# A change to a kernel

A Trainium2 kernel in raw Bass. Each change is traced through the code before it is run; then its result is given, and at the end why.

## The inputs

From the reference program:

~~~python
kernel_name = 'mk_conv_attn_hybrid_d2_conv_nchw256_a6ef21'
~~~

The reference program's inputs, by name, type and shape:

~~~text
x: float32 [4, 256, 64, 64]
L0_conv_Wq: float32 [256, 256]
L0_conv_bq: float32 [256]
L0_conv_Wk: float32 [256, 256]
L0_conv_bk: float32 [256]
L0_conv_Wv: float32 [256, 256]
L0_conv_bv: float32 [256]
L0_conv_Wo: float32 [256, 256]
L0_conv_bo: float32 [256]
L1_attn_Wp: float32 [128, 256]
L1_attn_bp: float32 [128]
L1_attn_Wg: float32 [1, 128]
L1_ffn_router_w: float32 [8, 256]
L1_ffn_w1: float32 [8, 256, 256]
L1_ffn_b1: float32 [8, 256]
L1_ffn_w2: float32 [8, 256, 256]
L1_ffn_b2: float32 [8, 256]
~~~

## The kernel

This version passes the check below. Parts that the changes do not touch are left out, as marked.

~~~python
import concourse.bass as bass
from concourse import mybir
from contextlib import ExitStack
LAG = {"N": -2, "A": -1, "V": -1, "B": 0, "C": 1, "D": 2, "E": 3, "S": 3}
EVERY = {}
def stage_runs(stage, at, blocks):
    return 0 <= at < blocks and at % EVERY.get(stage, 1) == 0
def stage_count(stage, at, blocks):
    return -(-min(max(at, 0), blocks) // EVERY.get(stage, 1))
class Iteration:
    def __init__(self, base, off, blocks):
        self.base, self.off, self.blocks = base, off, blocks
    def runs(self, stage):
        if self.base is not None:
            return True
        return stage_runs(stage, self.off - LAG[stage], self.blocks)
    def block(self, stage):
        at = self.off - LAG[stage]
        return at if self.base is None else self.base * 2 + at
    def pair(self, stage, back=0):
        at = (self.off - LAG[stage] - back) // 2
        return at if self.base is None else self.base + at
    def parity(self, stage):
        return (self.off - LAG[stage]) % 2
    def before(self):
        return Iteration(self.base, self.off - 1, self.blocks)
# ... lines 27 to 30 left out
        self.sem, self.order = sem, order.split()
    def count(self, it, event):
        n = 0
        for e in self.order:
            n += 1 if it.runs(e[0]) else 0
            if e == event:
                break
        else:
            raise KeyError(event)
        slope = 0
        for e in self.order:
            lag = LAG[e[0]]
            if it.base is None:
                n += stage_count(e[0], it.off - lag, it.blocks)
            else:
                n += it.off - lag
                slope += 2
        return n if it.base is None else it.base * slope + n
    def wait(self, eng, it, event):
        if it.runs(event[0]):
            eng.wait_ge(self.sem, self.count(it, event))
# ... lines 52 to 55 left out
def hybrid(nc, x, wqT, wkT, wvT, wo, bq, bk, bv, bo, wpT, bp, wg, rwT, w1, b1, w2, b2, out):
# ... lines 57 to 64 left out
    P = 128
    NI, C, H, W = x.shape
    CC = C // P
# ... lines 68 to 70 left out
    BT = ROWS * W
    KT = BT // P
    IB = H // ROWS
# ... lines 74 to 79 left out
    A = wpT.shape[1]
    E = rwT.shape[1]
    WIN = 64
    SCALE = float(C) ** -0.5
    EPS, TOKEN_EPS = 1e-5, 1e-5
    FAR = 1e30
    CAP = NT + BT
    NJ = 2 * NT // BT + E - 1
    SPARE = NJ - 2 * NT // BT
    ROOM = E * CAP + SPARE * BT
# ... lines 90 to 92 left out
    with ctx:
        def sb(name, shape, dt=f32):
            return ctx.enter_context(nc.sbuf_tensor(name, shape, dt))
        def sem(name):
            return ctx.enter_context(nc.semaphore(name))
        def sig(name, order):
            return Signal(sem(name), order)
# ... lines 100 to 103 left out
        ident = sb("ident", [P, P])
        group = sb("group", [P, P])
        onesb = sb("onesb", [P, P], bf16)
        earlier = sb("earlier", [P, P], bf16)
        far2 = sb("far2", [P, NBR])
        edge = sb("edge", [P, 1])
# ... lines 110 to 124 stand in the diff
        g1 = sb("g1", [P, CC])
        g2 = sb("g2", [P, CC])
        g3 = sb("g3", [P, CC])
# ... lines 128 to 134 left out
        XROWS = 3
# ... lines 136 to 141 left out
        m_bank = [ctx.enter_context(nc.psum_tensor(f"m_bank{i}", [P, 512], f32)) for i in range(4)]
        s_bank = [ctx.enter_context(nc.psum_tensor(f"s_bank{i}", [P, 512], f32)) for i in range(2)]
        t_bank = ctx.enter_context(nc.psum_tensor("t_bank", [P, 512], f32))
        o_bank = ctx.enter_context(nc.psum_tensor("o_bank", [P, 512], f32))
        last_blocks = ExitStack()
        def kb(name, shape, dt=f32):
            return last_blocks.enter_context(nc.sbuf_tensor(name, shape, dt))
        WHOLE = 8
        REST = NJ - WHOLE
# ... lines 151 to 158 stand in the diff
        less = kb("less", [P, KT])
        more = kb("more", [P, KT])
        spread = kb("spread", [P, 2, KT])
        besti = kb("besti", [P, KT, 8], u32)
# ... lines 163 to 170 left out
        count = kb("count", [P, E])
# ... lines 172 to 180 left out
        def tb(name, shape, dt=f32):
            return tokens_only.enter_context(nc.sbuf_tensor(name, shape, dt))
# ... lines 183 to 189 left out
        def pb(name, shape, dt=f32):
            return prep.enter_context(nc.sbuf_tensor(name, shape, dt))
        ones = pb("ones", [P, P])
# ... lines 193 to 197 left out
        wq_s = pb("wq_s", [P, CC, C])
        wk_s = pb("wk_s", [P, CC, C])
        wv_s = pb("wv_s", [P, CC, C])
        wo_s = pb("wo_s", [P, CC, C])
        bq_s = pb("bq_s", [P, CC, 1])
        bk_s = pb("bk_s", [P, CC, 1])
# ... lines 204 to 209 stand in the diff
        x_in = [sem(f"x_in{i}") for i in range(XROWS)]
        w_experts = sem("w_experts")
# ... lines 212 to 218 left out
        scale_step = sem("scale_step")
        g_sum = sem("g_sum")
# ... lines 221 to 226 stand in the diff
            for at, n, r in ((W, BT, row * ROWS), (0, W, (row * ROWS + H - 1) % H),
                             (W + BT, W, (row * ROWS + ROWS) % H)):
                src = xv[:, :, bass.ds(img, 1), bass.ds(r * W, n)]
                eng.dma_start(raw[:, slot, :, at:at + n], src).then_inc(x_in[slot], 16)
# ... lines 231 to 234 left out
        def block_means(eng, img):
            for c in range(CC):
                last = eng.bn_aggr(mv[:, c, :], stats[:, c, img * IB:(img + 1) * IB, :].rearrange("p a b -> p (a b)"))
            last.then_inc(scale_step, 1)
            eng.wait_ge(scale_step, img * 10 + 1)
# ... lines 240 to 251 stand in the diff
            eng.tensor_tensor(g3[:, :], g2[:, :], mv[:, :, 1], ALU.add).then_inc(scale_step, 1)
# ... lines 253 to 259 stand in the diff
            eng.tensor_tensor(g[:, :], g[:, :], halves[:, 0, 0:CC], ALU.pow).then_inc(roots, 1)
        def channel_variance(eng, img):
            eng.wait_ge(roots, img * 2 + 1)
            eng.tensor_tensor(g3[:, :], g2[:, :], g2[:, :], ALU.mult).then_inc(scale_step, 1)
            eng.wait_ge(scale_step, img * 10 + 7)
            eng.tensor_tensor(g3[:, :], g3[:, :], mv[:, :, 1], ALU.mult).then_inc(scale_step, 1)
            eng.wait_ge(scale_step, img * 10 + 8)
            eng.tensor_scalar(g3[:, :], g3[:, :], EPS, None, ALU.add).then_inc(scale_step, 1)
        def image_scales(eng, img):
            eng.wait_ge(roots, img * 2 + 2)
            eng.tensor_tensor(s_all[:, :, img], g3[:, :], g2[:, :], ALU.mult).then_inc(scale_step, 1)
            eng.wait_ge(scale_step, img * 10 + 10)
# ... lines 272 to 275 left out
            eng.sem_inc(left[part], 1)
# ... lines 277 to 288 stand in the diff
            load_rows(eng, 0)
# ... lines 290 to 420 left out
        def prologue_vector(eng):
# ... lines 422 to 424 left out
            eng.wait_ge(w_in, 16 * 12)
            eng.tensor_copy(bqb[:, :, :], bq_s[:, :, :].broadcast_to([P, CC, P])).then_inc(dve_const, 1)
# ... lines 427 to 432 stand in the diff
            eng.tensor_reduce(edge[:, :], far[:, :, 0:PW:PW - 1], AX.XY, ALU.min)
            eng.tensor_scalar(base[:, 0, :], base0[:, 0, :], float(CAP), None, ALU.mult)
# ... lines 435 to 453 left out
        def lb(name, shape, dt=f32):
            return loop1.enter_context(nc.sbuf_tensor(name, shape, dt))
# ... lines 456 to 464 left out
        at = lb("at", [P, 2, 2, P])
        xt = lb("xt", [P, KT, C])
        lowest = lb("lowest", [P, KT])
# ... lines 468 to 485 stand in the diff
        hops = normed[:, 1, 0:WHOLE * E].rearrange("p (a b) -> p a b", b=E)
# ... lines 487 to 491 left out
        split = sem("split")
# ... lines 493 to 496 left out
        blanked = sem("blanked")
# ... lines 498 to 507 stand in the diff
        s_full = [sig(f"s_full{i}", f"BS{i} BS{i + 2}") for i in range(2)]
        s_taken = [sig(f"s_taken{i}", f"BS{i} BS{i + 2}") for i in range(2)]
        tiles = lambda s: " ".join(f"{s}{k}" for k in range(KT))
        at_full = sig("at_full", tiles("BAT"))
        at_taken = sig("at_taken", tiles("BAT"))
        o_full = sig("o_full", tiles("BAV"))
        t_ready = sig("t_ready", tiles("Bt"))
# ... lines 515 to 532 stand in the diff
        halo_ready = sig("halo_ready", "Nhalo")
        xb_ready = sig("xb_ready", "Axb")
        scattered = [sem(f"scattered{i}") for i in range(2)]
        cleared = sem("cleared")
        def alone(eng, *waits):
            for s, v in waits:
                eng.wait_ge(s, v)
            eng.sem_inc(passed, 1)
# ... lines 541 to 550 left out
        def image_of(it, back):
            at_ = it.off + back
            return at_ // IB if at_ % IB == 0 and 0 < at_ // IB < NI else None
        def column(ap, at):
            return ap[:, at:at + 1] if isinstance(at, int) else ap[:, bass.ds(at, 1)]
        flat = "p a b -> p (a b)"
# ... lines 557 to 575 left out
        def fill_tail(eng, e):
            row = eng.value_load(tail_i[0:1, e:e + 1], min_val=0, max_val=E * CAP)
# ... lines 578 to 616 left out
        def token_loop_tensor(eng):
# ... lines 618 to 620 left out
            def begin(it, job):
                taken[bank_of[job]].wait_before(eng, it, job)
                return m_bank[bank_of[job]]
            def end(last, job):
                last.then_inc(full[bank_of[job]].sem, 1)
            def moved(it, job):
                taken[bank_of[job]].wait(eng, it, job)
# ... lines 628 to 632 left out
            def logits(it, k):
# ... lines 634 to 638 left out
                bank = s_bank[k % 2]
# ... lines 640 to 642 left out
            def attend(it, k):
                par = it.parity("B")
# ... lines 645 to 650 left out
            def weigh(it, k):
                par = it.parity("B")
# ... lines 653 to 663 left out
            def transposed(it, job, src, k0, per_tile):
                bank = begin(it, job)
                for k in (k0, k0 + 1):
                    for c in range(CC):
                        col = (k - k0) * C + c * P if per_tile else c * 2 * P + (k - k0) * P
                        last = eng.transpose(bank[:, col:col + P], src(k, c), ident[:, :])
                end(last, job)
            def values(it, j):
                par, job = it.parity("A"), "VV0" if j == 0 else f"AV{j}"
                if j <= 1:
                    band_ready.wait(eng, it.before(), "Nbl")
                bank = begin(it, job)
                end(exact(bank[:, 0:C + 2], lambda h, c: band[:, par, h, c, j * P:(j + 1) * P],
                          lambda h, c: wvo2[:, h, c, :]), job)
            def queries(it, co):
                par = it.parity("A")
                if co == 0:
                    band_ready.wait(eng, it.before(), "Nbl")
                bank = begin(it, f"AR{co}")
                end(exact(bank[:, :], lambda h, c: wqk2[:, h, c, co * P:(co + 1) * P],
                          lambda h, c: band[:, par, h, c, W:W + BT]), f"AR{co}")
            def window(it, k):
                par, job = it.parity("C"), f"Cwin{k}"
                wx_ready.wait(eng, it, f"Cwx{k}")
# ... lines 688 to 727 stand in the diff
                eng.matmul(bank[:, 0:E], earlier[:, :], chosen[:, 0, :], start=True, stop=True)
                for j in range(KT):
                    last = eng.matmul(bank[:, (j + 1) * E:(KT + 1) * E].rearrange("p (k e) -> p k e", e=E), onesb[:, :],
# ... lines 731 to 733 left out
                end(last, "Epos")
            def x_turned(it, k0):
                xb_ready.wait(eng, it.before(), "Axb")
# ... lines 737 to 750 stand in the diff
                    for j in range(0 if it.runs("V") else 1, 2):
# ... lines 752 to 765 left out
                if b:
                    attend(it, 1)
# ... lines 768 to 800 stand in the diff
                    attend(it, 3)
                if c:
                    window(it, 3)
# ... lines 804 to 809 left out
        def token_loop_scalar(eng):
# ... lines 811 to 813 left out
            def take(it, job, out_, in_=None, func=ACT.Copy, **k):
                i = bank_of[job]
                full[i].wait(eng, it, job)
                src = m_bank[i][:, 0:out_.free_size()] if in_ is None else in_
                eng.activation(out_, src, func, **k).then_inc(taken[i].sem, 1)
# ... lines 819 to 822 left out
            def expo(it, k):
                s_taken[k % 2].wait(eng, it, f"BS{k}")
                eng.activation(ex[:, k % 2, :], sm[:, k % 2, :], ACT.Exp,
                               bias=lowest[:, k:k + 1], scale=-1.0,
                               accum_out=den[:, k:k + 1]).then_inc(exp_ready.sem, 1)
# ... lines 828 to 831 left out
            def pair_of(dst, k0):
                return dst[:, :, k0 * P:(k0 + 2) * P]
            def bank2(job):
                return m_bank[bank_of[job]][:, :].rearrange("p (a b) -> p a b", a=CC)
            def x_taken(it, k0):
                t_ready.wait(eng, it.before(), f"Bt{k0 + 1}")
                take(it, "BX01" if k0 == 0 else "BX23", xt[:, k0:k0 + 2, :].rearrange(flat))
            def value_taken(it, j):
                take(it, "VV0" if j == 0 else f"AV{j}", vv[:, value_slot(it.block("A"), j), :])
# ... lines 841 to 849 stand in the diff
            def gated_rows(it):
# ... lines 851 to 859 stand in the diff
                eng.wait_ge(x_in[slot], blk // XROWS * 48 + 48)
                if blk % IB == 0:
                    eng.wait_ge(scaled_images, img + 1)
                band_ready.wait(eng, it.before(), "Nbl")
                for cc in range(CC):
                    last = eng.activation(
                        normed[:, cc, W:W + BT], raw[:, slot, cc, W:W + BT], ACT.Identity,
                        bias=b_all[:, cc, img:img + 1], scale=s_all[:, cc, img:img + 1])
                last.then_inc(main_ready.sem, 1)
            def band_upper(it):
                if it.runs("B"):
                    s_full[1].wait(eng, it, "BS3")
                main_ready.wait(eng, it, "Nmain")
# ... lines 873 to 882 stand in the diff
                    full[bank_of["Cwin0"]].wait(eng, it.before(), "Cwin0")
                eng.activation(wx[:, it.parity("C"), 0, k, :], xn1[:, k, :], ACT.Copy, scale=gg[:, k:k + 1])\
                   .then_inc(wx_high.sem, 1)
            def x_biased(it):
                par, slot = it.parity("A"), it.block("A") % XROWS
                for cc in range(CC):
# ... lines 889 to 894 stand in the diff
                eng.activation(fell[:, it.parity("D"), :], fall[:, :], ACT.Exp).then_inc(share.sem, 1)
            def body(it):
# ... lines 897 to 899 left out
                if it.off == NB:
                    eng.wait_ge(w_experts, 16 * 2 * CC)
                    s_full[1].wait(eng, it.before(), "BS3")
# ... lines 903 to 923 left out
                if b:
# ... lines 925 to 952 stand in the diff
                if b:
# ... lines 954 to 956 left out
                if a:
# ... lines 958 to 963 stand in the diff
                if it.off == NB + 1:
# ... lines 965 to 999 left out
        def token_loop_vector(eng):
            enter(eng, 0)
            eng.wait_ge(prepared, 1)
            eng.memset(xn1[:, :, :], 0.0).then_inc(cleared, 1)
            eng.memset(tail_id[:, :, :, :], 0.0).then_inc(zeroed, 1)
            eng.memset(blank[:, :, :], 0.0).then_inc(zeroed, 1)
            eng.wait_ge(cleared, 1)
# ... lines 1007 to 1013 stand in the diff
            def step(it, sgn, event, last):
                last.then_inc(sgn.sem, 1)
                sgn.wait(eng, it, event)
# ... lines 1017 to 1023 stand in the diff
                if n == 0:
                    alone(eng, (ln.sem, ln.count(it, "Cst1")))
                else:
                    alone(eng, (ln.sem, ln.count(it.before(), "Cst2")))
# ... lines 1028 to 1030 left out
            def variance(it, n):
                if n == 0:
# ... lines 1033 to 1052 stand in the diff
                eng.reciprocal(spread[:, pd, :], rs[:, 1, :])
                done(ln2_step, eng.tensor_scalar(tn[:, pd, :, C + 5], mv4[:, 1, :, 0], 0.5, None, ALU.mult))
            def mask(it, k):
                bank = s_bank[k % 2]
                waits = [(s_full[k % 2].sem, s_full[k % 2].count(it, f"BS{k}"))]
                user = it if k >= 2 else it.before()
                if user.runs("B"):
                    waits.append((exp_ready.sem, exp_ready.count(user, f"BE{(k - 2) % KT}")))
                alone(eng, *waits)
# ... lines 1062 to 1068 left out
            def tokens(it, k):
                rden_ready.wait(eng, it, f"Brd{k}")
                blk = it.block("B")
                if k % 2 == 0:
# ... lines 1073 to 1079 stand in the diff
                if bias is None:
                    last = eng.tensor_tensor(dst, src, upper_.bitcast(f32), ALU.subtract)
                else:
                    last = eng.scalar_tensor_tensor(dst, src, bias, upper_.bitcast(f32), ALU.add, ALU.subtract)
                last.then_inc(taken[bank_of[job]].sem, 1)
            def query_part(it, co):
                pa, job = it.parity("A"), f"AR{co}"
                lower_part(it, job, f"Ah{co}", rT[:, pa, 1, co, :], rT[:, pa, 0, co, :],
                           m_bank[bank_of[job]][:, :], r_bias[:, co, :])
            def gated_part(it, k):
                par = it.parity("C")
                wx_high.wait(eng, it, f"Cwh{k}")
                eng.scalar_tensor_tensor(wx[:, par, 1, k, :], xn1[:, k, :], gg[:, k:k + 1],
                                         wx[:, par, 0, k, :].bitcast(f32), ALU.mult, ALU.subtract)\
                   .then_inc(wx_ready.sem, 1)
# ... lines 1095 to 1132 stand in the diff
                for j in range(2):
                    last = eng.tensor_tensor(hot[:, j, :, :],
# ... lines 1135 to 1138 left out
            def placed(it):
                i, b = bank_of["Epos"], it.block("E")
                full[i].wait(eng, it, "Epos")
                step(it, route, "Ewhere", eng.tensor_tensor(where[:, :, :],
                                              m_bank[i][:, 0:KT * E].rearrange("p (a b) -> p a b", b=E),
                                              base[:, b:b + 1, :].broadcast_to([P, KT, E]), ALU.add))
# ... lines 1145 to 1148 left out
            def band_lower(it):
                par = it.parity("N")
# ... lines 1151 to 1175 left out
            def body(it):
# ... lines 1177 to 1199 left out
                    mean_scaled(it)
                if it.off > NB and e:
# ... lines 1202 to 1208 stand in the diff
                    query_part(it, 1)
                if it.off <= NB and e:
# ... lines 1211 to 1225 left out
                        lower_parts(eng, x)
                if d:
# ... lines 1228 to 1233 stand in the diff
                    for x in range(0, 2):
                        lower_parts(eng, x)
# ... lines 1236 to 1278 left out
        def token_loop_gpsimd(eng):
# ... lines 1280 to 1293 left out
            def row_tails(it):
# ... lines 1295 to 1297 left out
                if blk >= 2:
                    eng.wait_ge(scattered[pe], it.pair("E") * (32 * KT))
# ... lines 1300 to 1302 left out
                eng.tensor_scalar(more[:, :], fell[:, pe, :], 1.0, 1.0, ALU.mult, ALU.add).then_inc(tailed_rows.sem, 1)
                tailed_rows.wait(eng, it, "Em")
                eng.tensor_tensor(tn[:, pe, :, C + 2], more[:, :], wholes[:, 0, 0:KT], ALU.pow).then_inc(tailed_rows.sem, 1)
                tailed_rows.wait(eng, it, "Ep")
                eng.tensor_tensor(tn[:, pe, :, C + 3], less[:, :], tn[:, pe, :, C + 2], ALU.mult).then_inc(tailed_rows.sem, 1)
# ... lines 1308 to 1314 stand in the diff
                            sent, bass.IndirectOffsetOnAxis(slot_s[:, par, j, k:k + 1], 0),
                            tn[:, par, k, :], None).then_inc(scattered[par], 16)
            def halo_rows(it):
# ... lines 1318 to 1321 left out
                if last_band.runs("N"):
                    waits.append((band_ready.sem, band_ready.count(last_band, "Nbl")))
# ... lines 1324 to 1358 left out
        def eb(name, shape, dt=f32):
            return loop2.enter_context(nc.sbuf_tensor(name, shape, dt))
        XIN = 3
        YB = 3
# ... lines 1363 to 1378 left out
        def ob(name, shape, dt=f32):
            return sorting.enter_context(nc.sbuf_tensor(name, shape, dt))
# ... lines 1381 to 1392 left out
        GOT, FIN, TOT = 3, 2, 2
# ... lines 1394 to 1400 stand in the diff
        fin_out = [sem(f"fin_out{i}") for i in range(FIN)]
# ... lines 1402 to 1411 left out
        LAG.update(L=-3, X=-2, H=0, Y=1, Z=2)
# ... lines 1413 to 1428 left out
        def rest_of_tiles(eng):
# ... lines 1430 to 1447 left out
            for n_, back in enumerate((1, 2, 4)):
                src, dst = scan[:, n_ % 2, :, :], scan[:, 1 - n_ % 2, :, :]
# ... lines 1450 to 1490 left out
        def tiles_loop(eng, n, body, first=-3):
# ... lines 1492 to 1804 left out
        rwT=turned(L1_ffn_router_w), w1=L1_ffn_w1, b1=by_partition(L1_ffn_b1), w2=L1_ffn_w2, b2=L1_ffn_b2)
# ... lines 1806 to 1816 left out
~~~

## The check

Each version is built for the chip and then run in the instruction-level simulator with its race detector on. The run must end, and the outputs must be finite and agree with the reference within bounds. A version can fail by a data race, a semaphore race, a deadlock, NaN or inf, wrong values, a read of memory that it has not written, or a refusal by the build. The simulator fills memory that was never written with NaN and refuses most reads of bytes that still belong to an earlier tile.

## Change 1, to the kernel above

~~~diff
--- before.py
+++ after.py
@@ -110,15 +110,18 @@
         halves = sb("halves", [P, 2, 4])
         wholes = sb("wholes", [P, 1, 4])
         expert_ids = sb("expert_ids", [P, E])
-        rw_s = sb("rw_s", [P, CC, E])
+        PR = A + E
+        ONE = C + E
+        XC = C + E + 2
+        wpr = sb("wpr", [P, CC, PR])
+        bpr = sb("bpr", [P, 2, PR], f32r)
+        onesr = sb("onesr", [P, P], f32r)
+        wg_rows = sb("wg_rows", [P, A])
         band_cur = sb("band_cur", [P, P], f32r)
         band_prev = sb("band_prev", [P, P], f32r)
         r_bias = sb("r_bias", [P, CC, 1])
         q_const = sb("q_const", [P, 1])
         o_bias = sb("o_bias", [P, CC, 1])
-        wp_s = sb("wp_s", [P, CC, A])
-        bp_s = sb("bp_s", [P, 1])
-        wg_s = sb("wg_s", [P, 1])
         s_all = sb("s_all", [P, CC, NI])
         b_all = sb("b_all", [P, CC, NI])
         mv = sb("mv", [P, CC, 2])
@@ -151,8 +154,6 @@
         TOP = CAP // BT
         assert WHOLE <= 2 * (NB - 2) - (E - 1)
         tn = kb("tn", [P, 2, KT, CR])
-        tnT = kb("tnT", [P, CC, BT])
-        logit = kb("logit", [P, KT, E])
         best = kb("best", [P, KT, 8])
         fall = kb("fall", [P, KT])
         fell = kb("fell", [P, 2, KT])
@@ -204,6 +205,10 @@
         bv_s = pb("bv_s", [P, CC, 1])
         bo_s = pb("bo_s", [P, CC, 1])
         bqb = pb("bqb", [P, CC, P])
+        bp_rows = pb("bp_rows", [P, A])
+        bp_high = pb("bp_high", [P, A], f32r)
+        bp_low = pb("bp_low", [P, A])
+        bp_both = pb("bp_both", [P, 2, PR])
         XR = 8
         xs = pb("xs", [P, XR, CC, BT])
         w_in = sem("w_in")
@@ -221,6 +226,7 @@
         roots = sem("roots")
         scaled_images = sem("scaled_images")
         prepared = sem("prepared")
+        biased = sem("biased")
         passed = sem("passed")
         def load_rows(eng, blk):
             img, row, slot = blk // IB, blk % IB, blk % XROWS
@@ -240,12 +246,12 @@
             eng.tensor_copy(g1[:, :], mv[:, :, 0]).then_inc(scale_step, 1)
         def group_product(eng, img, n, bank):
             eng.wait_ge(scale_step, img * 10 + (2, 5)[n])
-            return eng.matmul(bank[:, 64 + 32 * n:64 + 32 * n + CC], group[:, :], (g1, g3)[n][:, :],
+            return eng.matmul(bank[:, 288 + 32 * n:288 + 32 * n + CC], group[:, :], (g1, g3)[n][:, :],
                               start=True, stop=True)
         def group_spread(eng, img, bank):
             if img == 0:
                 eng.wait_ge(g_sum, 1)
-            eng.tensor_tensor(g2[:, :], g1[:, :], bank[:, 64:64 + CC], ALU.subtract).then_inc(scale_step, 1)
+            eng.tensor_tensor(g2[:, :], g1[:, :], bank[:, 288:288 + CC], ALU.subtract).then_inc(scale_step, 1)
             eng.wait_ge(scale_step, img * 10 + 3)
             eng.tensor_tensor(g2[:, :], g2[:, :], g2[:, :], ALU.mult).then_inc(scale_step, 1)
             eng.wait_ge(scale_step, img * 10 + 4)
@@ -253,7 +259,7 @@
         def group_variance(eng, img, bank):
             if img == 0:
                 eng.wait_ge(g_sum, 2)
-            eng.tensor_scalar(g2[:, :], bank[:, 96:96 + CC], EPS, None, ALU.add).then_inc(scale_step, 1)
+            eng.tensor_scalar(g2[:, :], bank[:, 320:320 + CC], EPS, None, ALU.add).then_inc(scale_step, 1)
         def group_root(eng, img, n):
             eng.wait_ge(scale_step, img * 10 + (6, 9)[n])
             g = (g2, g3)[n]
@@ -277,12 +283,13 @@
         def enter(eng, part):
             eng.wait_ge(left[part], 5)
         def prologue_sync(eng):
-            for dst, src in ((wq_s, wqT), (wk_s, wkT), (wv_s, wvT), (wo_s, wo), (wp_s, wpT), (rw_s, rwT)):
-                eng.dma_start(dst[:, :, :], src.rearrange("(c p) n -> p c n", p=P)).then_inc(w_in, 16)
+            for dst, src in ((wq_s[:, :, :], wqT), (wk_s[:, :, :], wkT), (wv_s[:, :, :], wvT), (wo_s[:, :, :], wo),
+                             (wpr[:, :, 0:A], wpT), (wpr[:, :, A:PR], rwT)):
+                eng.dma_start(dst, src.rearrange("(c p) n -> p c n", p=P)).then_inc(w_in, 16)
             for dst, src in ((bq_s, bq), (bk_s, bk), (bv_s, bv), (bo_s, bo)):
                 eng.dma_start(dst[:, :, :], src.unsqueeze(2)).then_inc(w_in, 16)
-            eng.dma_start(bp_s[:, :], bp).then_inc(w_in, 16)
-            eng.dma_start(wg_s[:, :], wg).then_inc(w_in, 16)
+            eng.dma_start(bp_rows[:, :], bp.rearrange("a b -> (a b)").partition_broadcast(P)).then_inc(w_in, 16)
+            eng.dma_start(wg_rows[:, :], wg.rearrange("a b -> (a b)").partition_broadcast(P)).then_inc(w_in, 16)
             for i in range(XR):
                 eng.dma_start(xs[:, i, :, :], xv[:, :, i // IB, i % IB * BT:(i % IB + 1) * BT])\
                    .then_inc(x_seen[i], 16)
@@ -427,6 +434,21 @@
             eng.wait_ge(pool_const, 23)
             eng.tensor_copy(band_cur[:, :], cur_s[:, :])
             eng.tensor_copy(band_prev[:, :], prev_s[:, :])
+            eng.tensor_copy(onesr[:, :], ones[:, :])
+            eng.memset(bp_both[:, :, :], 0.0)
+            eng.tensor_copy(bp_high[:, :], bp_rows[:, :]).then_inc(biased, 1)
+            eng.wait_ge(biased, 1)
+            eng.tensor_tensor(bp_low[:, :], bp_rows[:, :], bp_high[:, :].bitcast(f32), ALU.subtract)\
+               .then_inc(biased, 1)
+            eng.wait_ge(biased, 2)
+            eng.tensor_scalar(bp_low[:, :], bp_low[:, :], ident[:, 1:2], None, ALU.mult).then_inc(biased, 1)
+            eng.wait_ge(biased, 3)
+            for n in range(2):
+                last = eng.scalar_tensor_tensor(bp_both[:, n, 0:A], bp_high[:, :].bitcast(f32), ident[:, 0:1],
+                                                bp_low[:, :], ALU.mult, ALU.add)
+            last.then_inc(biased, 1)
+            eng.wait_ge(biased, 4)
+            eng.tensor_copy(bpr[:, :, :], bp_both[:, :, :])
             eng.tensor_copy(far2[:, 0:REAL].rearrange("p (a b) -> p a b", b=W), far[:, :, 1:W + 1])
             eng.tensor_copy(far2[:, REAL:REAL + 4], far[:, :, 0])
             eng.tensor_copy(far2[:, REAL + 4:NBR], far[:, :, PW - 1])
@@ -468,18 +490,21 @@
         den = lb("den", [P, KT])
         rden = lb("rden", [P, KT])
         TT = 3
-        tt = lb("tt", [P, TT, KT, C])
+        tt = lb("tt", [P, TT, KT, C + E])
         bn6 = lb("bn6", [P, 2, KT, 6])
         mv4 = lb("mv4", [P, 2, KT, 2])
         ve = lb("ve", [P, 2, KT])
         mean_rs = lb("mean_rs", [P, KT])
+        mean_rs2 = lb("mean_rs2", [P, KT])
         rs = lb("rs", [P, 2, KT])
-        xn1 = lb("xn1", [P, KT, C + 2])
+        std1 = lb("std1", [P, KT])
+        xn1 = lb("xn1", [P, KT, XC])
         xn1T = lb("xn1T", [P, CC, BT])
-        pT = lb("pT", [P, BT])
+        th = lb("th", [P, KT, A])
+        gl = lb("gl", [P, KT])
         eg = lb("eg", [P, KT])
         gg = lb("gg", [P, KT])
-        wx = lb("wx", [P, 2, 2, KT, C + 2], f32r)
+        wx = lb("wx", [P, 2, 2, KT, XC], f32r)
         wden = lb("wden", [P, KT])
         upto = normed[:, 0, WHOLE * E:WHOLE * E + E * E].rearrange("p (a b) -> p a b", b=E)
         past = normed[:, 0, 0:WHOLE * E].rearrange("p (a b) -> p a b", b=E)
@@ -498,10 +523,10 @@
         zeroed = sem("zeroed")
         tailed = sem("tailed")
         jiota = sem("jiota")
-        JOBS = ("VV0 AV1 AR0 Epos BX01 AR1 Dtr01 Dtr23 Ctr01 Ctr23 Drouter Cproj AV2 Cgate BX23 AV4 Cwin0 AV3 "
-                "Cwin1 Cwin2 Cwin3").split()
+        JOBS = ("VV0 AV1 AR0 Epos BX01 AR1 Ctr01 Ctr23 Cp01 Cp23 AV2 BX23 AV4 AV3 Cwin0 Cwin1 Cwin2 Cwin3").split()
         bank_of = {job: i % 4 for i, job in enumerate(j for j in JOBS if j != "VV0")}
         bank_of["VV0"] = bank_of["AV1"]
+        bank_of["Cwin3"] = bank_of["Cwin0"]
         orders = [" ".join(j for j in JOBS if bank_of[j] == i) for i in range(4)]
         full = [sig(f"full{i}", orders[i]) for i in range(4)]
         taken = [sig(f"taken{i}", orders[i]) for i in range(4)]
@@ -515,18 +540,20 @@
         exp_ready = sig("exp_ready", tiles("BE"))
         rden_ready = sig("rden_ready", tiles("Brd"))
         ln1_step = sig("ln1_step", "Cst1 Cag1 Cve1 Cms1")
-        ln2_step = sig("ln2_step", "Dag2 Dve2 Dtn Dss Cst2")
-        xn1_ready = sig("xn1_ready", "Cxn1")
+        ln2_step = sig("ln2_step", "Dag2 Dve2 Dms2 Dss Cst2")
+        tn_ready = sig("tn_ready", "Dtn")
+        xn1_ready = sig("xn1_ready", "Cxn01 Cxn23")
+        th_ready = sig("th_ready", "Cth01 Cth23")
+        eg_ready = sig("eg_ready", "Ceg")
         root = sig("root", "Drs2 Crs1")
-        gate_step = sig("gate_step", "Cg1 Cg")
+        gate_step = sig("gate_step", "Cdot Crs Cg1 Cg")
         wx_high = sig("wx_high", tiles("Cwh"))
         wx_ready = sig("wx_ready", tiles("Cwx"))
         high = sig("high", "Ah0 Ah1")
         band_high = sig("band_high", "Nbh")
         band_ready = sig("band_ready", "Nbl")
         wden_ready = sig("wden_ready", tiles("Cwd"))
-        route = sig("route", "Ewhere Ebase Eprod Eslotf Esl Dbest Dbesti Dfall Didf Dhot DM "
-                             "")
+        route = sig("route", "Ewhere Ebase Eprod Eslotf Esl Dbest Dbesti Dgap Dfall Didf Dhot DM")
         share = sig("share", "De")
         tailed_rows = sig("tailed_rows", "Em Ep Es")
         main_ready = sig("main_ready", "Nmain")
@@ -688,40 +715,27 @@
                 alone = k == 0 and it.block("C") % IB == 0
                 bank = begin(it, job)
                 for h in range(2):
-                    last = eng.matmul(bank[:, 0:C + 2], band_cur[:, :], wx[:, par, h, k, :], start=(h == 0),
+                    last = eng.matmul(bank[:, 0:XC], band_cur[:, :], wx[:, par, h, k, :], start=(h == 0),
                                       stop=(alone and h == 1))
                 if not alone:
                     for h in range(2):
                         before = wx[:, 1 - par, h, KT - 1, :] if k == 0 else wx[:, par, h, k - 1, :]
-                        last = eng.matmul(bank[:, 0:C + 2], band_prev[:, :], before, start=False, stop=(h == 1))
+                        last = eng.matmul(bank[:, 0:XC], band_prev[:, :], before, start=False, stop=(h == 1))
                 end(last, job)
-            def gate_product(it):
-                moved(it, "Ctr01")
-                moved(it, "Ctr23")
-                bank = begin(it, "Cproj")
-                for cc in range(CC):
-                    last = eng.matmul(bank[:, :], wp_s[:, cc, :], xn1T[:, cc, :], start=(cc == 0),
-                                      stop=(cc == CC - 1))
-                end(last, "Cproj")
-            def gates(it):
-                moved(it, "Cproj")
-                bank = begin(it, "Cgate")
-                for k in range(KT):
-                    last = eng.matmul(bank[:, k:k + 1], pT[:, k * P:(k + 1) * P], wg_s[:, :], start=True,
-                                      stop=True)
-                end(last, "Cgate")
-            def router(it):
-                moved(it, "Dtr01")
-                moved(it, "Dtr23")
-                bank = begin(it, "Drouter")
-                for k in range(KT):
+            def gate_product(it, k0):
+                job = f"Cp{k0}{k0 + 1}"
+                moved(it, f"Ctr{k0}{k0 + 1}")
+                bank = begin(it, job)
+                eng.matmul(bank[:, 0:2 * PR], onesr[:, :], bpr[:, :, :].rearrange(flat), start=True, stop=False)
+                for k in (k0, k0 + 1):
                     for cc in range(CC):
-                        last = eng.matmul(bank[:, k * E:(k + 1) * E], tnT[:, cc, k * P:(k + 1) * P],
-                                          rw_s[:, cc, :], start=(cc == 0), stop=(cc == CC - 1))
-                for n in range(2):
-                    if image_of(it, 6 - n):
-                        last = group_product(eng, image_of(it, 6 - n), n, bank)
-                end(last, "Drouter")
+                        last = eng.matmul(bank[:, (k - k0) * PR:(k - k0 + 1) * PR], xn1T[:, cc, k * P:(k + 1) * P],
+                                          wpr[:, cc, :], start=False, stop=(k > k0 and cc == CC - 1))
+                if k0 == 0:
+                    for n in range(2):
+                        if image_of(it, 6 - n):
+                            last = group_product(eng, image_of(it, 6 - n), n, bank)
+                end(last, job)
             def positions(it):
                 route.wait(eng, it.before(), "DM")
                 bank = begin(it, "Epos")
@@ -737,14 +751,10 @@
                 transposed(it, "BX01" if k0 == 0 else "BX23",
                            lambda k, cc: xb[:, it.parity("B"), cc, k * P:(k + 1) * P], k0, True)
             def gated_turned(it, k0):
-                xn1_ready.wait(eng, it, "Cxn1")
+                xn1_ready.wait(eng, it, f"Cxn{k0}{k0 + 1}")
                 transposed(it, f"Ctr{k0}{k0 + 1}", lambda k, cc: xn1[:, k, cc * P:(cc + 1) * P], k0, False)
-            def tokens_turned(it, k0):
-                ln2_step.wait(eng, it, "Dtn")
-                transposed(it, f"Dtr{k0}{k0 + 1}",
-                           lambda k, cc: tn[:, it.parity("D"), k, cc * P:(cc + 1) * P], k0, False)
             def body(it):
-                a, b, c, d, e = (it.runs(s) for s in "ABCDE")
+                a, b, c, e = (it.runs(s) for s in "ABCE")
                 if b:
                     logits(it, 0)
                 if a:
@@ -768,33 +778,26 @@
                     logits(it, 3)
                     weigh(it, 0)
                     attend(it, 2)
-                if d:
-                    tokens_turned(it, 0)
-                    tokens_turned(it, 2)
                 if c:
                     gated_turned(it, 0)
                     gated_turned(it, 2)
-                if d:
-                    router(it)
                 if b:
                     weigh(it, 1)
                 if c:
-                    gate_product(it)
+                    gate_product(it, 0)
+                    gate_product(it, 2)
                 if a:
                     values(it, 2)
-                if c:
-                    gates(it)
                 if b:
                     x_turned(it, 2)
                 if a:
                     values(it, 4)
                 if b:
                     weigh(it, 2)
-                if c:
-                    window(it, 0)
                 if a:
                     values(it, 3)
                 if c:
+                    window(it, 0)
                     window(it, 1)
                     window(it, 2)
                 if b:
@@ -841,9 +844,6 @@
             def query_taken(it, co):
                 upper(it, f"AR{co}", f"Ah{co}", rT[:, it.parity("A"), 0, co, :], func=ACT.Identity,
                       bias=r_bias[:, co, :])
-            def tokens_taken(it, k0):
-                job = f"Dtr{k0}{k0 + 1}"
-                take(it, job, pair_of(tnT, k0), bank2(job))
             def gated_taken(it, k0):
                 job = f"Ctr{k0}{k0 + 1}"
                 take(it, job, pair_of(xn1T, k0), bank2(job))
@@ -851,9 +851,10 @@
                 ln1_step.wait(eng, it, "Cms1")
                 wx_ready.wait(eng, it.before(), "Cwx3")
                 for k in range(KT):
-                    last = eng.activation(xn1[:, k, 0:C], tt[:, it.block("C") % TT, k, :], ACT.Identity,
+                    last = eng.activation(xn1[:, k, 0:C], tt[:, it.block("C") % TT, k, 0:C], ACT.Identity,
                                           bias=mean_rs[:, k:k + 1], scale=rs[:, 0, k:k + 1])
-                last.then_inc(xn1_ready.sem, 1)
+                    if k % 2:
+                        last.then_inc(xn1_ready.sem, 1)
             def main_rows(it):
                 blk = it.block("N")
                 slot, img = blk % XROWS, blk // IB
@@ -873,10 +874,16 @@
                 halo_ready.wait(eng, it, "Nhalo")
                 eng.activation(band[:, it.parity("N"), 0, :, :], normed[:, :, :], ACT.Copy)\
                    .then_inc(band_high.sem, 1)
-            def projected(it):
-                take(it, "Cproj", pT[:, :], func=ACT.Tanh, bias=bp_s[:, :])
+            def projected(it, k0):
+                job = f"Cp{k0}{k0 + 1}"
+                i = bank_of[job]
+                full[i].wait(eng, it, job)
+                eng.activation(th[:, k0:k0 + 2, :],
+                               m_bank[i][:, 0:2 * PR].rearrange("p (k n) -> p k n", k=2)[:, :, 0:A], ACT.Tanh)\
+                   .then_inc(th_ready.sem, 1)
             def gates_taken(it):
-                take(it, "Cgate", eg[:, :], func=ACT.Exp, scale=-1.0)
+                gate_step.wait(eng, it, "Cdot")
+                eng.activation(eg[:, :], gl[:, :], ACT.Exp, scale=-1.0).then_inc(eg_ready.sem, 1)
             def gated_upper(it, k):
                 if k == 0:
                     gate_step.wait(eng, it, "Cg")
@@ -889,6 +896,15 @@
                     last = eng.activation(xb[:, par, cc, :], raw[:, slot, cc, W:W + BT], ACT.Identity,
                                           bias=o_bias[:, cc, :])
                 last.then_inc(xb_ready.sem, 1)
+            def scaled(it):
+                pd = it.parity("D")
+                if it.block("D") >= 2:
+                    eng.wait_ge(scattered[pd], it.pair("D") * (32 * KT))
+                ln2_step.wait(eng, it, "Dms2")
+                for k in range(KT):
+                    last = eng.activation(tn[:, pd, k, 0:C], tt[:, it.block("D") % TT, k, 0:C], ACT.Identity,
+                                          bias=mean_rs2[:, k:k + 1], scale=rs[:, 1, k:k + 1])
+                last.then_inc(tn_ready.sem, 1)
             def fallen(it):
                 route.wait(eng, it, "Dfall")
                 tailed_rows.wait(eng, it.before(), "Em")
@@ -925,28 +941,24 @@
                     take_at(it, 1)
                 if c:
                     gated_rows(it)
-                if d:
-                    tokens_taken(it, 0)
-                    tokens_taken(it, 2)
                 if c:
                     gated_taken(it, 0)
                     gated_taken(it, 2)
                 if n:
                     band_upper(it)
                 if c:
-                    projected(it)
-                    gates_taken(it)
+                    projected(it, 0)
+                    projected(it, 2)
                 if a:
                     value_taken(it, 2)
                 if b:
                     take_at(it, 2)
+                    x_taken(it, 2)
                 if c:
+                    gates_taken(it)
                     gated_upper(it, 0)
                     gated_upper(it, 1)
                     gated_upper(it, 2)
-                if b:
-                    x_taken(it, 2)
-                if c:
                     gated_upper(it, 3)
                 if a:
                     value_taken(it, 4)
@@ -958,6 +970,8 @@
                     value_taken(it, 3)
                 if b:
                     take_at(it, 3)
+                if d:
+                    scaled(it)
                 if it.off == NB:
                     for x in range(E // 2, E):
                         upper_parts(eng, x)
@@ -1007,7 +1021,7 @@
             for i in range(2):
                 eng.tensor_copy(sm[:, i, REAL:NBR], far2[:, REAL:NBR]).then_inc(cleared, 1)
             eng.wait_ge(cleared, 3)
-            eng.memset(xn1[:, :, C:C + 1], 1.0).then_inc(cleared, 1)
+            eng.memset(xn1[:, :, ONE:ONE + 1], 1.0).then_inc(cleared, 1)
             eng.memset(besti[:, :, :].rearrange(flat), 0).then_inc(cleared, 1)
             def done(sgn, last):
                 last.then_inc(sgn.sem, 1)
@@ -1017,7 +1031,7 @@
             def statistics(it, n):
                 blk = it.block("C" if n == 0 else "C")
                 for k in range(KT):
-                    last = eng.bn_stats(bn6[:, n, k, :], tt[:, blk % TT, k, :])
+                    last = eng.bn_stats(bn6[:, n, k, :], tt[:, blk % TT, k, 0:C])
                 last.then_inc((ln1_step, ln2_step)[n].sem, 1)
             def aggregates(it, n):
                 ln = (ln1_step, ln2_step)[n]
@@ -1033,20 +1047,17 @@
                     ln1_step.wait(eng, it, "Cag1")
                 else:
                     ln2_step.wait(eng, it, "Dag2")
+                    tn_ready.wait(eng, it.before(), "Dtn")
                 done((ln1_step, ln2_step)[n], eng.tensor_scalar(ve[:, n, :], mv4[:, n, :, 1], TOKEN_EPS, None, ALU.add))
             def mean_scaled(it):
                 root.wait(eng, it, "Crs1")
+                eng.tensor_tensor(std1[:, :], ve[:, 0, :], rs[:, 0, :], ALU.mult)
                 done(ln1_step, eng.scalar_tensor_tensor(mean_rs[:, :], mv4[:, 0, :, 0], -1.0, rs[:, 0, :],
                                                         ALU.mult, ALU.mult))
-            def scaled(it):
-                pd = it.parity("D")
-                if it.block("D") >= 2:
-                    eng.wait_ge(scattered[pd], it.pair("D") * (32 * KT))
+            def mean_scaled2(it):
                 root.wait(eng, it, "Drs2")
-                for k in range(KT):
-                    last = eng.tensor_scalar(tn[:, pd, k, 0:C], tt[:, it.block("D") % TT, k, :], mv4[:, 1, k, 0:1],
-                                             rs[:, 1, k:k + 1], ALU.subtract, ALU.mult)
-                done(ln2_step, last)
+                done(ln2_step, eng.scalar_tensor_tensor(mean_rs2[:, :], mv4[:, 1, :, 0], -1.0, rs[:, 1, :],
+                                                        ALU.mult, ALU.mult))
             def spreads(it):
                 pd = it.parity("D")
                 root.wait(eng, it, "Drs2")
@@ -1073,7 +1084,7 @@
                     job = "BX01" if k == 0 else "BX23"
                     taken[bank_of[job]].wait(eng, it, job)
                 o_full.wait(eng, it, f"BAV{k}")
-                eng.scalar_tensor_tensor(tt[:, blk % TT, k, :], o_bank[:, 0:C], rden[:, k:k + 1],
+                eng.scalar_tensor_tensor(tt[:, blk % TT, k, 0:C], o_bank[:, 0:C], rden[:, k:k + 1],
                                          xt[:, k, :], ALU.mult, ALU.add).then_inc(t_ready.sem, 1)
             def lower_part(it, job, event, dst, upper_, src, bias=None):
                 high.wait(eng, it, event)
@@ -1095,38 +1106,53 @@
             def gates_turned(it, k):
                 i = bank_of[f"Cwin{k}"]
                 full[i].wait(eng, it, f"Cwin{k}")
-                done(wden_ready, eng.reciprocal(wden[:, k:k + 1], m_bank[i][:, C:C + 1]))
+                done(wden_ready, eng.reciprocal(wden[:, k:k + 1], m_bank[i][:, ONE:ONE + 1]))
             def windowed(it, k):
                 i = bank_of[f"Cwin{k}"]
                 row = tt[:, it.block("C") % TT, k, :]
                 wden_ready.wait(eng, it, f"Cwd{k}")
-                eng.scalar_tensor_tensor(row, m_bank[i][:, 0:C], wden[:, k:k + 1], row, ALU.mult, ALU.add)\
+                eng.scalar_tensor_tensor(row, m_bank[i][:, 0:C + E], wden[:, k:k + 1], row, ALU.mult, ALU.add)\
                    .then_inc(taken[i].sem, 1)
+            def dots(it, k0):
+                i = bank_of[f"Cp{k0}{k0 + 1}"]
+                th_ready.wait(eng, it, f"Cth{k0}{k0 + 1}")
+                if k0 == 0 and image_of(it, 6):
+                    group_spread(eng, image_of(it, 6), m_bank[i])
+                if k0 == 0 and image_of(it, 5):
+                    group_variance(eng, image_of(it, 5), m_bank[i])
+                for k in (k0, k0 + 1):
+                    last = eng.tensor_tensor_reduce(out=th[:, k, :], in0=th[:, k, :], in1=wg_rows[:, :], scale=1.0,
+                                                    scalar=0.0, op0=ALU.mult, op1=ALU.add, accum_out=gl[:, k:k + 1])
+                if k0 == 2:
+                    last.then_inc(gate_step.sem, 1)
+                eng.tensor_copy(xn1[:, k0:k0 + 2, C:C + E],
+                                m_bank[i][:, 0:2 * PR].rearrange("p (k n) -> p k n", k=2)[:, :, A:PR])\
+                   .then_inc(taken[i].sem, 1)
+            def routed_part(it):
+                for job in ("Cp01", "Cp23"):
+                    taken[bank_of[job]].wait(eng, it, job)
+                done(gate_step, eng.tensor_tensor(tt[:, it.block("C") % TT, :, C:C + E], xn1[:, :, C:C + E],
+                                                  std1[:, :].unsqueeze(2).broadcast_to([P, KT, E]), ALU.mult))
             def opened(it):
-                taken[bank_of["Cgate"]].wait(eng, it, "Cgate")
+                eg_ready.wait(eng, it, "Ceg")
+                gate_step.wait(eng, it, "Crs")
                 done(gate_step, eng.tensor_scalar(gg[:, :], eg[:, :], 1.0, None, ALU.add))
             def closed(it):
                 gate_step.wait(eng, it, "Cg1")
                 done(gate_step, eng.reciprocal(gg[:, :], gg[:, :]))
             def best_of(it):
-                i = bank_of["Drouter"]
-                full[i].wait(eng, it, "Drouter")
-                if image_of(it, 6):
-                    group_spread(eng, image_of(it, 6), m_bank[i])
-                if image_of(it, 5):
-                    group_variance(eng, image_of(it, 5), m_bank[i])
-                eng.tensor_copy(logit[:, :, :].rearrange(flat), m_bank[i][:, 0:KT * E])\
-                   .then_inc(taken[i].sem, 1)
-                alone(eng, (taken[i].sem, taken[i].count(it, "Drouter")))
+                scores = tt[:, it.block("D") % TT, :, C:C + E]
                 for k in range(KT):
-                    last = eng.max(best[:, k, :], logit[:, k, :])
+                    last = eng.max(best[:, k, :], scores[:, k, :])
                 last.then_inc(route.sem, 1)
                 alone(eng, (route.sem, route.count(it, "Dbest")))
                 for k in range(KT):
-                    last = eng.max_index(besti[:, k, :], best[:, k, :], logit[:, k, :])
+                    last = eng.max_index(besti[:, k, :], best[:, k, :], scores[:, k, :])
                 done(route, last)
                 share.wait(eng, it.before(), "De")
-                done(route, eng.tensor_tensor(fall[:, :], best[:, :, 1], best[:, :, 0], ALU.subtract))
+                step(it, route, "Dgap", eng.tensor_tensor(fall[:, :], best[:, :, 1], best[:, :, 0], ALU.subtract))
+                root.wait(eng, it, "Drs2")
+                done(route, eng.tensor_tensor(fall[:, :], fall[:, :], rs[:, 1, :], ALU.mult))
             def choices(it):
                 route.wait(eng, it, "Dbesti")
                 step(it, route, "Didf", eng.tensor_copy(idf[:, :, :], besti[:, :, 0:2]))
@@ -1202,7 +1228,7 @@
                     placed(it)
                     sending(it)
                 if d:
-                    scaled(it)
+                    mean_scaled2(it)
                 if it.off <= NB and e:
                     placed(it)
                 if a:
@@ -1228,6 +1254,10 @@
                     best_of(it)
                 if n:
                     band_lower(it)
+                if c:
+                    dots(it, 0)
+                    dots(it, 2)
+                    routed_part(it)
                 if d:
                     choices(it)
                 if it.off == NB:
@@ -1308,7 +1338,8 @@
             def send(it, k0, k1):
                 par = it.parity("S")
                 if k0 == 0:
-                    alone(eng, (route.sem, route.count(it, "Esl")), (tailed_rows.sem, tailed_rows.count(it, "Es")))
+                    alone(eng, (route.sem, route.count(it, "Esl")), (tailed_rows.sem, tailed_rows.count(it, "Es")),
+                          (tn_ready.sem, tn_ready.count(it.before(), "Dtn")))
                 for k in range(k0, k1):
                     for j in range(2):
                         eng.indirect_dma_start(
@@ -1394,7 +1425,7 @@
         HALVES = 2 * NB
         HK = KT // 2
         got = eb("got", [P, GOT, HK, 2, C])
-        tot = tnT[:, :, :].rearrange("p a b -> p (a b)").rearrange("p (n k c) -> p n k c", n=TOT, k=HK)
+        tot = eb("tot", [P, TOT, HK, C])
         fin = tn[:, :, :, :].rearrange("p a k c -> p (a k c)")[:, 0:FIN * CC * BT]\
             .rearrange("p (n c t) -> p n c t", n=FIN, c=CC)
         got_in = [sem(f"got_in{i}") for i in range(GOT)]
~~~

### Trace

1. Hunks, in the diff's order.
- Constants: `wpr`, `bpr`, `onesr`, `wg_rows` come in; `rw_s`, `wp_s`, `bp_s`, `wg_s`, `tnT`, `logit` go; `ONE = C + E`, `XC = C + E + 2`.
- Prep buffers `bp_rows`, `bp_high`, `bp_low`, `bp_both`; semaphore `biased`.
- Group statistics move from PSUM columns 64/96 to 288/320.
- Sync prologue: new DMA destinations. Vector prologue: builds `bpr`.
- Loop buffers: wider `tt`, `xn1`, `wx`; new `th`, `gl`, `std1`, `mean_rs2`; `pT` goes.
- JOBS: router, token-transpose and gate jobs go, `Cp01`/`Cp23` come in; `Cwin3` is put on `Cwin0`'s bank.
- Signals: `Dms2`, `Dtn` on `tn_ready`, `Cxn01/23`, `Cth`, `Ceg`, `Cdot Crs`, `Dgap`.
- TensorE body is reordered. ScalarE gains `scaled`, `projected(k0)`, and `gates_taken` from `gl`.
- VectorE loses `scaled`; gains `mean_scaled2`, `dots`, `routed_part`; `best_of` reads `tt`.
- `send` waits on `tn_ready`; `tot` becomes its own buffer.

2. Prologue. The DMA count is 6 + 4 + 2 = 12, as `w_in, 16 * 12` asks. `bp_both` is zeroed, and row 0 gets `bp_high`, row 1 `bp_low`, through `ident[:, 0:1]` and `ident[:, 1:2]`; the steps are chained by `biased` 1 to 4. Multiplying by all-ones sums rows 0 and 1 to the bias, and columns A to PR get zero. The operands are f32r copies made by VectorE. The values are right.

3. PSUM columns. The old `pT` and `bp_s` put the projection on 128 partitions, so A is 128; with E = 8, PR is 136 and 2*PR = 272. Does 288 collide? It does not. The group matmuls use `start=True` in the same bank after all accumulation there has finished; by the Trainium skill's PSUM page such a start clears bits, not data, so the 272 finished columns stay.

4. Banks. Leaving out `VV0`, the cycle gives bank 0: VV0 AV1 AR1 Cp23 AV3; bank 1: AR0 Ctr01 AV2 Cwin0 Cwin3; bank 2: Epos Ctr23 BX23 Cwin1; bank 3: BX01 Cp01 AV4 Cwin2. The new TensorE body issues the changed jobs in this order on each bank, and `begin` waits for the preceding take. For `Cp01`, ScalarE reads the bank first, then VectorE after `th_ready.wait`, and VectorE's copy raises `taken`. The two reads do not overlap.

5. Router arithmetic. Is dropping the mean term a value error? `xn1` has zero channel mean, and the window average of gated `xn1` keeps that, so the mean of `tt` does not change between the norms. `std1 * (xn1 @ rw)` plus the windowed product is therefore (tt − mean) @ rw. The second `rs` scales `fall`, and a positive scale leaves the order of experts alone. The values agree.

6. `xn1` and `th` reuse. `gated_rows` waits for the earlier `Cwx3`. `dots` writes columns C to C+E after VectorE's own earlier `gated_part`, which waited `wx_high`. `gated_upper` waits `Cg`, later than `Crs`. The next `Tanh` follows `full` of the next `Cp01`, itself behind `taken` of this one. These accesses are ordered.

7. `tt` slots. `scaled` on ScalarE reads slot (off−2) % 3, and `tokens` one trip later writes slot (off+1) % 3, the same slot. `tokens` waits `taken` of BX01, which ScalarE raises in the next trip, after `scaled` on its own strict FIFO queue. That closes it.

8. `tn` as read by `send`. S has lag 3, D has lag 2: `tn_ready.count(it.before(), "Dtn")` names block off−3, the block sent. The wait covers the main columns 0 to C.

9. The removed VectorE `scaled` carried `eng.wait_ge(scattered[pd], it.pair("D") * (32 * KT))`. That wait is now only on ScalarE. Which VectorE writes to `tn` stood behind it? `spreads` ends with `eng.tensor_scalar(tn[:, pd, :, C + 5], mv4[:, 1, :, 0], ...)`. Its whole body is printed: `root.wait(eng, it, "Drs2")`, the reciprocal into `spread`, and this write. It has no `scattered` wait of its own.

10. Run it. At off = 3, S has block 0, and gpsimd issues the scatters of `tn[:, 0, k, :]`: four k by two j, each `then_inc(scattered[0], 16)`, totalling 128. Each reads the full row, column C+5 included. At off = 4, D has block 2, parity 0, pair 1: the required value is 1 * 32 * 4 = 128. ScalarE waits for it in `scaled`, near the end of its body. VectorE goes through `mean_scaled2`, then `spreads`, and writes `tn[:, 0, :, C + 5]` without asking.

11. Could another chain carry the scatter's completion to VectorE in time?
- `ln2_step` is ordered "Dms2 Dss Cst2", so `spreads` lies between `mean_scaled2` and the next statistics on VectorE; ScalarE's `scaled` waits only for `Dms2`, and no printed VectorE wait there depends on its result.
- `variance` waits `tn_ready.wait(eng, it.before(), "Dtn")`: at off = 4 that is block 1, which needed no `scattered` wait. On a middle trip it carries the scatter of block off−5; `spreads` needs off−4.
- `row_tails` on gpsimd waits for E's parity, `it.pair("E")`: at off = 4, E is block 1 and `blk >= 2` is false. Later it too covers off−5.
- `root` is the power step's signal; no printed line makes it follow the scatter of off−4. gpsimd having issued the DMA is not its completion: the DMA page of the Trainium skill makes the full semaphore count the evidence that a transfer has finished.

So the DMA read of column C+5 and the VectorE write to it are unordered from off = 4 through the last D trip.

12. Other places. VectorE's `dots` needs `Cp01`, which now comes after `weigh(it, 1)`, so `tokens(it, 0)` has to stand before `dots`; the deciding body lines are left out. Placement of `channel_variance` is likewise unseen. The space total cannot be formed; `tnT` and `pT` leave while `tot` and `th` replace them in like size.

13. Weighing: the arithmetic, bank cycle and new signals hold on the printed lines. The lost `scattered` wait before `spreads` is the concrete fault, present on every schedule as a missing order and met first at off = 4. The forecast is a data race on `tn[:, pd, :, C + 5]`. A hang from unseen VectorE ordering is the main alternative.

Verdict before the run: it fails with a data race (chance of passing: 12 in 100).

### Result

The version failed with a data race.

~~~text
RaceCondition: Single-core race (core 0)
WRITE(tn) without proper synchronization with prior op READ(tn) that updates scattered0 to 32, but this WRITE only waited on scattered0 >= 0. The prior op is SDMA packets on SWDGE queue 0 (qPoolDynamic) engines 0,1,2,3,4,5,6,7,8,9,10,11,12,13,14,15 (#1 on engine 0).
Prior Instruction I-3880 :  PL DMACopy out=[dt.float32@sent_set:[[262, 138752], [1, 262]]] in=[dt.float32@tn_set:[[2096, 128], [1, 262]], dt.int32@slot_s_set+4:[[16, 128], [1, 1]], R[Pool_last_index_3878]] queue=qPoolDynamic mode=Copy oob_is_err=True cce_op=AluOpType.bypass single_packet=False ant_dge_precooked=False  update:S[scattered0]+=16
Current Instruction I-24537 : DVE TensorScalarPtr out=[dt.float32@tn_set+261:[[2096, 128], [262, 4]]] in=[dt.float32@mv4_set+8:[[16, 128], [2, 4]], 0.5] op0=AluOpType.mult reverse0=False op1=AluOpType.bypass reverse1=False apply_transpose=False is_tensor_scalar_addr=False is_scalar_tensor_tensor=False is_tensor_tensor_scan=False negate_second_output=False  update:S[ln2_step]++1
~~~

## Trying a fix

Steps 9 to 11 found this fault: `tn_set+261` is C + 5 with C = 256, the DVE write comes from `spreads`, and the prior SWDGE read updates `scattered0` to 32 while VectorE waited only for 0. VectorE needs its own `scattered` wait; `mean_scaled2` stands where the removed one stood, ahead of `spreads`.

~~~diff
--- before.py
+++ after.py
@@ -1056,4 +1056,7 @@
                                                         ALU.mult, ALU.mult))
             def mean_scaled2(it):
+                pd = it.parity("D")
+                if it.block("D") >= 2:
+                    eng.wait_ge(scattered[pd], it.pair("D") * (32 * KT))
                 root.wait(eng, it, "Drs2")
                 done(ln2_step, eng.scalar_tensor_tensor(mean_rs2[:, :], mv4[:, 1, :, 0], -1.0, rs[:, 1, :],
~~~

The signal order `Dms2 Dss` puts `mean_scaled2` before `spreads`, so the write to column C + 5 follows all eight scatters of the block two before. The awaited scatters are issued one trip earlier and need only the `Dtn` of the trip before that, so no cycle appears. No signal count or buffer changes. The remaining risk is a second fault in left-out body lines, such as the place of `channel_variance`, or an access moved between engines. Chance of passing: 77 in 100.

The patched version passed the check.

The run confirms the order and shows no second fault in the simulator; no chip ran the patched version. The patch cures the fault. It holds `mean_rs2` too, which needs no scatter finished; `spreads`, before its write to `tn`, is the tighter place. The forecast's "need only the `Dtn`" is false: `send` also waits for `Esl` and `Es`. The freedom from a cycle is borne out.

## Why change 1 failed

The deciding rule is from the Trainium skill's DMA page: only the full semaphore count shows that a DMA has finished. Before the change, VectorE's own `scaled` made that wait ahead of `spreads`, as "Dag2 Dve2 Dtn Dss Cst2" shows, and so protected the write that stayed behind. A chip has no such order either, so block 2's value could go out with block 0's rows (not run).

The trace in hindsight. The forecast was right. Step 9 decided it, by listing which VectorE write had stood behind the moved wait; steps 10 and 11 gave the trips and excluded the other chains, and they hold.

Step 12's order of `tokens(it, 0)` and `dots`, the place of `channel_variance` and the space total rest on left-out lines. The patched version adds only the wait and passed, so in the simulator those doubts are settled.

To carry over. When a step that waits for a DMA to finish reading a buffer moves to another engine, list every write to that buffer that stays on the old engine. Each one that touches bytes the DMA reads, even a single column, must still be ordered after those reads, for example by a wait for the full count, made on its own engine or carried to it by a signal.
